# A change to a kernel

A Trainium2 kernel in raw Bass. Each change is traced through the code before it is run; then its result is given, and at the end why.

## The inputs

From the reference program:

~~~python
kernel_name = 'mk_seq_postln_d1_jaxref_r8_88bb48'
~~~

The reference program's inputs, by name, type and shape:

~~~text
L0_attn_X: float32 [8, 256, 256]
L0_attn_ln_g: float32 [256]
L0_attn_ln_b: float32 [256]
L0_attn_Wq: float32 [256, 256]
L0_attn_bq: float32 [256]
L0_attn_Wk: float32 [256, 256]
L0_attn_bk: float32 [256]
L0_attn_Wv: float32 [256, 256]
L0_attn_bv: float32 [256]
L0_attn_Wo: float32 [256, 256]
L0_attn_bo: float32 [256]
L0_ffn_gate_w: float32 [64, 256]
L0_ffn_gate_up_proj: float32 [64, 256, 192]
L0_ffn_down_proj: float32 [64, 96, 256]
L0_ffn_shared_gate_w: float32 [192, 256]
L0_ffn_shared_up_w: float32 [192, 256]
L0_ffn_shared_down_w: float32 [256, 192]
~~~

## The kernel

This version passes the check below. Parts that the changes do not touch are left out, as marked.

~~~python
from contextlib import ExitStack
import numpy as np
import concourse.bass as bass
from concourse import mybir
ALU = mybir.AluOpType
ACT = mybir.ActivationFunctionType
AX = mybir.AxisListType.X
F32 = mybir.dt.float32
BF16 = mybir.dt.bfloat16
U32 = mybir.dt.uint32
P = 128
D = 256
KD = D // P
NB = 8
S = 256
TILES = S // P
NT = NB * TILES
T = NB * S
NH = 16
# ... lines 20 to 22 left out
TOPK = 6
CAP = 64
FI = 96
# ... lines 26 to 31 stand in the diff
STACK = 6 * DH
NEGMAX = 3
MASKED = -1e30
SENT = 2
C_PROB = D
C_SENT = C_PROB + E
C_SLOT = C_SENT + SENT
# ... lines 39 to 44 stand in the diff
RRING = 3
def moe_block_kernel(nc, io):
    with ExitStack() as ctx:
        def sb(name, shape, dt=F32):
            return ctx.enter_context(nc.sbuf_tensor(name, shape, dt))
        def sem(name):
            return ctx.enter_context(nc.semaphore(name))
        def sems(name, n):
            return [sem(f"{name}{i}") for i in range(n)]
        def dram(name, shape, dt=F32):
            return nc.dram_tensor(name, shape, dt, kind="Internal").ap()
# ... lines 56 to 67 stand in the diff
        wq = sb("wq", [P, KD, D])
        wk = sb("wk", [P, KD, D])
        wv = sb("wv", [P, KD, D])
        wo = sb("wo", [P, NH // 4, D])
# ... lines 72 to 77 left out
        bias3 = sb("bias3", [3, 2, D], BF16)
        x_all = sb("x_all", [P, NT, D])
# ... lines 80 to 87 left out
        qs = sb("qs", [STACK + NEGMAX, 2, NH, S], BF16)
        ks = sb("ks", [STACK + NEGMAX, 2, NH, S], BF16)
# ... lines 90 to 94 left out
        probs = sb("probs", [P, 2, 3 * 512])
        rowsum = sb("rowsum", [P, S])
        rinv = sb("rinv", [P, S])
        oT = sb("oT", [P, NH // 4, S])
# ... lines 99 to 103 left out
        row = sb("row", [P, 2, TILES, ROW])
# ... lines 105 to 117 left out
        slot_idx = sb("slot_idx", [P, 2, TILES, 8], U32)
# ... lines 119 to 121 left out
        zeros = sb("zeros", [P, 4 * ROW])
# ... lines 123 to 131 left out
        dest_idx = sb("dest_idx", [P, GRING], U32)
        stats3 = sb("stats3", [P, 2, 6])
        mv3 = sb("mv3", [P, 2, 2])
        ve3 = sb("ve3", [P, 2])
# ... lines 136 to 143 stand in the diff
        result = rest[:]
        weights_flat = wgu[:].rearrange("p n e k i -> p (n e k i)")
        routed = weights_flat[:, 0:RRING * TOPK * D].rearrange("p (c j d) -> p c j d", c=RRING, j=TOPK)
        y = weights_flat[:, RRING * TOPK * D:(RRING * TOPK + 4) * D].rearrange("p (c d) -> p c d", c=4)
        psM = [ctx.enter_context(nc.psum_tensor(f"psM{i}", [P, 512], F32)) for i in range(2)]
        psE = [ctx.enter_context(nc.psum_tensor(f"psE{i}", [P, 512], F32)) for i in range(2)]
        psO = [ctx.enter_context(nc.psum_tensor(f"psO{i}", [P, 512], F32)) for i in range(2)]
        psG = [ctx.enter_context(nc.psum_tensor(f"psG{i}", [P, 512], F32)) for i in range(2)]
        wq_in = sem("wq_in")
        wkv_in = sem("wkv_in")
        weights_in = sem("weights_in")
        small_in = sem("small_in")
        bias3_in = sem("bias3_in")
        filled = sem("filled")
        x_in = sems("x_in", 3)
        consts = sem("consts")
        pool_step = sem("pool_step")
# ... lines 161 to 172 left out
        rest_done = sem("rest_done")
# ... lines 174 to 176 left out
        vs_done = sem("vs_done")
        parts_out = sems("parts_out", 2)
        stack_in = sems("stack_in", 2)
# ... lines 180 to 182 left out
        negmaxT_ps = sem("negmaxT_ps")
        negmaxT_done = sem("negmaxT_done")
# ... lines 185 to 191 stand in the diff
        oT_done = sem("oT_done")
        wo_ps = sem("wo_ps")
# ... lines 194 to 198 left out
        x1_done = sem("x1_done")
# ... lines 200 to 203 left out
        hraw_done = sem("hraw_done")
        route_step = sem("route_step")
# ... lines 206 to 212 stand in the diff
        hT_ps = sem("hT_ps")
# ... lines 214 to 220 stand in the diff
        wexp_in = sems("wexp_in", WRING)
        gT_ps = sem("gT_ps")
# ... lines 223 to 245 left out
        def count(b, per, k):
            it, c = b
            v = per * c + k
            return v if it is None else it * (2 * per) + v
        def count_half(b, per, k):
            it, c = b
            v = per * (c // 2) + k
            return v if it is None else it * per + v
        def wait(eng, s, value):
            if isinstance(value, int) and value <= 0:
                return
            eng.wait_ge(s, value)
        def wait_alone(eng, s, value):
            if isinstance(value, int) and value <= 0:
                return
            eng.wait_ge(s, value)
            if not isinstance(value, int):
                eng.nop(nofuse=True)
        def later(b, n):
            return (b[0], b[1] + n)
        def par(b):
# ... lines 267 to 290 stand in the diff
            with eng.Fori(0, NPAIR // WRING - 2) as it:
                for c in range(WRING, 2 * WRING):
                    step((it, c))
            for c in range(NPAIR - WRING, NPAIR):
                step((None, c))
        def nth(p, per, k):
            it, c = p
            v = per * c + k
            return v if it is None else it * (WRING * per) + v
        def nth_slot(p, ring, per, k):
            it, c = p
# ... lines 302 to 305 left out
        def _(sp):
# ... lines 307 to 323 left out
            def stack(b):
# ... lines 325 to 331 left out
                for m in range(2):
                    heads = slice(HH * m, HH * m + HH)
                    for part, (c0, n) in enumerate(COPIES):
                        sp.dma_start(qs[DH * c0:DH * (c0 + n), par(b), heads, :],
                                     src[m, 0:DH * n]).then_inc(stack_in[par(b)], 16)
                        sp.dma_start(ks[DH * c0:DH * (c0 + n), par(b), heads, :],
                                     src[2 + m, DH * part:DH * (part + 1)].unsqueeze(0).broadcast_to(
                                         (n, DH, HH * S))).then_inc(stack_in[par(b)], 16)
            def negmax_rows(b):
                wait_alone(sp, negmaxT_done, count(b, 1, 1))
# ... lines 342 to 370 stand in the diff
            def load_pair(p):
                c = p[1] % GRING
                wait_alone(sp, eo_low, nth(p, 1, 1 - GRING))
                wait_alone(sp, eo_high, nth(p, 1, 1 - GRING))
                wait_alone(sp, dest_done, nth(p, 1, 1 - GRING))
                sp.dma_start(gx[:, c], slot_rows[:, bass.ds(nth(p, 1, 0), 1)].rearrange(
# ... lines 377 to 407 left out
        def _(pool):
            g = nc.gpsimd
            g.memset(zeros[:], 0.0).then_inc(pool_step, 1)
            g.memset(ident[:], 0.0).then_inc(pool_step, 1)
            g.memset(before[:], 1.0).then_inc(pool_step, 1)
# ... lines 413 to 425 stand in the diff
                   allow_small_or_imprecise_dtypes=True).then_inc(consts, 1)
            for i in range(2):
                g.iota(row[:, i, :, C_DEST:C_DEST + 8], [[TOPK * P, TILES], [1, 8]],
                       base=1 + (i - 2) * TOPK * S, channel_multiplier=TOPK,
# ... lines 430 to 436 stand in the diff
                for e in range(2):
                    pool.dma_start(wgu[:, p, e], gu_rows[p, :, e]).then_inc(wexp_first, 16)
                pool.dma_start(wdn[:, p], dn_rows[p]).then_inc(wexp_first, 16)
            flat = routed_d.rearrange("(p n) d -> p (n d)", p=P)
            blank = 4 * D
            per_part = T * TOPK // P * D
# ... lines 443 to 449 stand in the diff
                wait(pool, ve1_done, count(b, 1, 1))
                g.tensor_tensor(rstd1[:], ve1[:], neg_half[:], ALU.pow).then_inc(rstd1_done, 1)
            def power_mid(b):
                wait_alone(pool, mv2_done, count(b, TILES, TILES))
# ... lines 454 to 494 stand in the diff
                wait_alone(pool, eo_high, nth(p, 1, 1))
                wait_alone(pool, dest_done, nth(p, 1, 1))
                g.indirect_dma_start(out=routed_d, out_offset=bass.IndirectOffsetOnAxis(
                    ap=dest_idx[:, c:c + 1], axis=0), in_=eo[:, c], in_offset=None,
                    bounds_check=T * TOPK - 1, oob_is_err=False).then_inc(eo_out[c], 16)
            pair_steps(pool, scatter)
            for n in range(NT):
                i = n % 2
                pool.wait_ge(mv3_done, n + 1)
                g.tensor_scalar(ve3[:, i:i + 1], mv3[:, i, 1:2], EPS, None, ALU.add).then_inc(ve3_done, 1)
# ... lines 505 to 508 left out
        def _(act):
# ... lines 510 to 517 left out
            def split_qk(b):
                if b[0] is None and b[1] == 0:
                    act.wait_ge(setup_v, 4)
                before_b = later(b, -1)
                if before_b[0] is not None or before_b[1] >= 0:
                    wait(act, parts_out[par(before_b)], count_half(before_b, 16, 16))
                for i in range(2):
                    wait(act, qk_ps, count(b, 2, i + 1))
                    for m in range(2):
                        s.activation(parts[:, 2 * i + m, 0], psG[1 - i][:, m * S:(m + 1) * S], ACT.Identity,
                                     bias=cols[:, 4 + 2 * i + m:5 + 2 * i + m]).then_inc(part1_done, 1)
                    wait(act, rest_done, count(b, 4, 2 * i + 2))
                    s.copy(parts[:, 2 * i:2 * i + 2, 1], rest[:, 2 * i:2 * i + 2]).then_inc(part2_done, 1)
            def values(b):
                wait(act, v_ps, count(b, 1, 1))
                wait(act, pv_ps, count(b, 4, -4))
                s.copy(vs[:, par(b), :, :, 0:DH],
                       psG[1][:].rearrange("p (t h d) -> p t h d", t=TILES, h=NH)).then_inc(vs_done, 1)
            def exponents(b):
                for u in range(12):
                    grp, j = divmod(u, 3)
# ... lines 539 to 543 left out
            def negmax_out(b):
                wait(act, negmaxT_ps, count(b, 1, 1))
                prev = later(b, -1)
                if prev[0] is not None or prev[1] >= 0:
                    wait(act, negmax_in[par(prev)], count_half(prev, 48, 48))
                s.copy(negmaxT[:], psG[1][0:3 * NH, 0:S // 2].bitcast(BF16)).then_inc(negmaxT_done, 1)
            def x1T_out(b):
                wait(act, x1T_ps, count(b, 1, 1))
                wait(act, gate_ps, count(b, 2, 0))
                s.copy(x1T[:].rearrange("p k t -> p (k t)"), psG[0][:]).then_inc(x1T_done, 1)
            def gate_out(b):
                for t in range(TILES):
                    wait(act, gate_ps, count(b, 2, t + 1))
                    wait(act, route_step, count(b, ROUTE_STEPS, 0))
# ... lines 558 to 581 stand in the diff
                s.activation(h_gate[:, t], hraw[:, bass.ds(tile_of(b, t), 1), 0:SI].rearrange("p o n -> p (o n)"),
                             ACT.Silu).then_inc(h_silu, 1)
            def shared_T(b, t):
                wait(act, hT_ps, count(b, TILES, t + 1))
                wait(act, sd_ps, count(b, TILES, t - 1))
                s.copy(hT[:, t].rearrange("p c q -> p (c q)"), psM[t][0:FI, 0:2 * P]).then_inc(hT_done, 1)
# ... lines 588 to 622 left out
        def _(dve):
# ... lines 624 to 628 left out
            v.memset(row[:, :, :, C_SENT:C_SENT + SENT], 2.0).then_inc(rank_read, 1)
# ... lines 630 to 636 left out
            v.tensor_copy(bias_part[:, 1], rest_row).then_inc(bias_split, 1)
            dve.wait_ge(bias_split, 3)
# ... lines 639 to 645 stand in the diff
            def x_tiles(b, t=None):
# ... lines 647 to 659 stand in the diff
                    v.tensor_scalar(xn[:, t], x_tiles(b, t), mv1[:, t, 0:1], rstd1[:, t:t + 1],
                                    ALU.subtract, ALU.mult).then_inc(xn_done, 1)
            def split_qk(b):
                for i in range(2):
                    for m in range(2):
                        mm = 2 * i + m
                        wait(dve, part1_done, count(b, 4, 2 * i + 2))
                        v.scalar_tensor_tensor(rest[:, mm], psG[1 - i][:, m * S:(m + 1) * S],
                                               cols[:, 4 + mm:5 + mm], parts[:, mm, 0], ALU.add,
                                               ALU.subtract).then_inc(rest_done, 1)
                    wait(dve, part2_done, count(b, 2, i + 1))
                    two = slice(2 * i, 2 * i + 2)
                    v.tensor_tensor(parts[:, two, 2], rest[:, two], parts[:, two, 1],
                                    ALU.subtract).then_inc(part3_done, 1)
            def maxima(b, lo, hi):
                for u in range(lo, hi):
                    wait(dve, peak_ps, count(b, 12, u + 1))
                    if u < 4:
                        out, src = negmax[:, 0, 4 * u:4 * u + 4], psM[u % 2][:].rearrange("p (h k) -> p h k", h=4)
                    else:
                        w = u - 4
                        out, src = negmax[:, 1, 2 * w:2 * w + 2], psM[u % 2][:].rearrange("p (h k) -> p h k", h=2)
                    v.tensor_reduce(out, src, AX, ALU.max, negate=True).then_inc(peak_read, 1)
# ... lines 683 to 704 left out
            def norm_mid(b):
                wait(dve, wo_ps, count(b, 1, 1))
                v.tensor_tensor(z[:], psG[0][:].rearrange("p (t d) -> p t d", t=TILES), x_tiles(b),
                                ALU.add).then_inc(z_done, 1)
# ... lines 709 to 712 left out
                for t in range(TILES):
# ... lines 714 to 727 stand in the diff
                    wait_alone(dve, route_step, count(b, ROUTE_STEPS, done[0]))
# ... lines 729 to 734 stand in the diff
                                      ALU.subtract))
                wait(dve, lexp_done, count(b, 1, 1))
                chained(v.reduce_sum(lsum[:], lexp[:], AX))
                chained(v.reciprocal(linv[:], lsum[:]))
                chained(v.tensor_tensor(r[:, :, C_PROB:C_PROB + E], lexp[:],
                                        linv[:].unsqueeze(2).broadcast_to((P, TILES, E)), ALU.mult))
                loose(v.max(top8[:, 0], r[:, 0, C_PROB:C_SENT + SENT]))
                chained(v.max(top8[:, 1], r[:, 1, C_PROB:C_SENT + SENT]))
                loose(v.match_replace(left[:, 0], top8[:, 0], r[:, 0, C_PROB:C_SENT + SENT], -1.0))
# ... lines 744 to 749 stand in the diff
                v.tensor_tensor(slot[:], rank, slot_base[:], ALU.add).then_inc(rank_read, 1)
                wait_alone(dve, rank_read, count(b, 1, 2))
                loose(v.tensor_tensor(earlier[:, 0], earlier[:, 1], chosen[:, 1], ALU.add))
                chained(v.tensor_tensor(slot[:], slot[:], kept[:], ALU.mult))
                loose(v.max(r[:, 0, C_SLOT:C_SLOT + 8], slot[:, 0]))
                chained(v.max(r[:, 1, C_SLOT:C_SLOT + 8], slot[:, 1]))
# ... lines 756 to 783 stand in the diff
                v.tensor_tensor(h[:, t], h_gate[:, t],
# ... lines 785 to 794 stand in the diff
                wait_alone(dve, slots_in[c], nth_slot(p, GRING, 16, 16))
                v.tensor_scalar(own_slot[:], own_slot[:], float(P), None, ALU.add).then_inc(dest_step, 1)
                wait_alone(dve, dest_step, nth(p, 3, 1))
                v.scalar_tensor_tensor(match[:], gx[:, c, C_SLOT:C_SLOT + 8], own_slot[:], gx[:, c, C_DEST:C_DEST + 8],
# ... lines 799 to 802 left out
                wait_alone(dve, eo_out[c], nth_slot(p, GRING, 16, 0))
# ... lines 804 to 838 left out
            for n in range(NT):
# ... lines 840 to 845 left out
                v.tensor_tensor(y[:, n % 4], psE[i][:, 0:D], half_sum[:, i], ALU.add).then_inc(y_done, 1)
# ... lines 847 to 852 left out
            shift(NT - 1)
# ... lines 854 to 860 stand in the diff
                wait(pe, hraw_done, count(b, TILES, -2 * TILES))
                for k in range(KD):
                    for t in range(TILES):
                        ins = nc.tensor.transpose(psG[0][:, k * S + t * P:k * S + (t + 1) * P],
                                                  xn[:, t, k * P:(k + 1) * P], ident[:])
                ins.then_inc(xT_ps, 1)
            def project(b):
                if b[0] is None and b[1] == 0:
                    pe.wait_ge(setup_v, 6)
                    pe.wait_ge(wkv_in, 32)
                    pe.wait_ge(bias3_in, 48)
                wait(pe, xnT_done, count(b, KD, KD))
# ... lines 873 to 879 stand in the diff
                        for k in range(KD):
# ... lines 881 to 887 stand in the diff
                           start=k == 0, stop=False)
                    ins = mm(psG[1][:, t * D:(t + 1) * D], ones_bf[0:3, :], bias3[:, 0], start=False, stop=True)
                ins.then_inc(v_ps, 1)
            def peak(b, lo, hi):
                i = par(b)
                if lo == 0:
                    wait(pe, stack_in[i], count_half(b, 16 * 12, 16 * 12))
                for u in range(lo, hi):
                    wait(pe, peak_read, count(b, 12, u - 1))
                    bank = psM[u % 2]
                    if u < 4:
                        for j in range(4):
                            mm(bank[:, j * P:(j + 1) * P], qs[0:STACK, i, 4 * u + j, 0:P],
                               ks[0:STACK, i, 4 * u + j, 0:P], start=j == 0, stop=False, skip_group_check=True)
                        out, mask = bank[:].rearrange("p (h k) -> p h k", h=4), (P, 4, P)
                    else:
                        for j in range(2):
                            mm(bank[:, j * S:(j + 1) * S], qs[0:STACK, i, 2 * (u - 4) + j, P:S],
                               ks[0:STACK, i, 2 * (u - 4) + j, :], start=j == 0, stop=False,
                               skip_group_check=True)
# ... lines 908 to 918 stand in the diff
                ins.then_inc(negmaxT_ps, 1)
            def scores(b, u):
                i = par(b)
                grp, j = divmod(u, 3)
                if u == 0:
                    wait(pe, negmax_in[i], count_half(b, 48, 48))
                wait(pe, exp_done, count(b, 12, max(u - 1, 0)))
# ... lines 926 to 939 stand in the diff
                       start=True, stop=False, skip_group_check=True)
                for j in range(4):
                    ins = mm(bank[32 * j:32 * j + 32, P:S], vs[:, i, 1, 4 * grp + j],
# ... lines 943 to 1008 stand in the diff
                wait(pe, h_done, count(b, TILES, t + 1))
                wait(pe, hT_done, count(b, TILES, t - 1))
                for c in range(2):
                    ins = nc.tensor.transpose(psM[t][0:FI, c * P:(c + 1) * P], h[:, t, c * FI:(c + 1) * FI],
                                              ident[:])
                ins.then_inc(hT_ps, 1)
            def shared_down(b, t):
                wait(pe, hT_done, count(b, TILES, t + 1))
                wait(pe, sh_done, count(b, TILES, t - 1))
                for c in range(2):
                    ins = mm(psE[t][:, 0:D], hT[:, t, c], wsd[:, c], start=c == 0, stop=c == 1)
# ... lines 1020 to 1027 left out
            def rows_T(p):
# ... lines 1029 to 1031 left out
                for k in range(KD):
                    ins = nc.tensor.transpose(psG[i][:, k * P:(k + 1) * P], gx[:, c, k * P:(k + 1) * P], ident[:])
                ins.then_inc(gT_ps, 1)
            def gate_up(p):
# ... lines 1036 to 1039 left out
                for k in range(KD):
                    for e in range(2):
                        ins = mm(psO[i][CAP * e:CAP * (e + 1), 0:2 * FI], gxT[:, i, k, CAP * e:CAP * (e + 1)],
# ... lines 1043 to 1111 left out
~~~

## The check

Each version is built for the chip and then run in the instruction-level simulator with its race detector on. The run must end, and the outputs must be finite and agree with the reference within bounds. A version can fail by a data race, a semaphore race, a deadlock, NaN or inf, wrong values, a read of memory that it has not written, or a refusal by the build. The simulator fills memory that was never written with NaN and refuses most reads of bytes that still belong to an earlier tile.

## Change 1, to the kernel above

~~~diff
--- before.py
+++ after.py
@@ -26,6 +26,7 @@
 SI = 2 * FI
 NSLOT = E * CAP
 NPAIR = E // 2
+CLEARS = NSLOT // P // 8
 EPS = 1e-5
 Q_SCALE = DH ** -0.5
 COPIES = ((0, 3), (3, 2), (5, 1))
@@ -39,6 +40,7 @@
 C_DEST = C_SLOT + 8
 ROW = C_DEST + 8
 AWAY = 65536.0
+CHOOSE_STEPS = 11
 ROUTE_STEPS = 18
 WRING = 8
 GRING = 4
@@ -56,12 +58,12 @@
         parts_d = dram("parts_d", (2, 4, 3, P, S), BF16)
         slots_d = dram("slots_d", (NSLOT, ROW))
         routed_d = dram("routed_d", (T * TOPK, D))
-        x1_d = dram("x1_d", (T, D))
         ident = sb("ident", [P, P])
         ident_bf = sb("ident_bf", [P, P], BF16)
         before = sb("before", [P, P], BF16)
         ones_bf = sb("ones_bf", [P, P], BF16)
         upper = sb("upper", [P, P], BF16)
+        lower = sb("lower", [P, P], BF16)
         slot_base = sb("slot_base", [P, TILES, E])
         neg_half = sb("neg_half", [P, TILES])
         own_slot = sb("own_slot", [P, 1])
@@ -136,8 +138,7 @@
         rstd3 = sb("rstd3", [P, 4])
         shift3 = sb("shift3", [P, 2])
         attend_flat = probs[:].rearrange("p a b -> p (a b)")
-        x1_again = attend_flat[:, 0:2 * TILES * D].rearrange("p (i t d) -> p i t d", i=2, t=TILES)
-        gx = attend_flat[:, 2 * TILES * D:2 * TILES * D + GRING * ROW].rearrange("p (c r) -> p c r", c=GRING)
+        gx = attend_flat[:, 0:GRING * ROW].rearrange("p (c r) -> p c r", c=GRING)
         eo = oT[:]
         gxT = z[:].rearrange("p i (k q) -> p i k q", k=KD)
         half_sum = xn[:]
@@ -185,7 +186,6 @@
         negmax_in = sems("negmax_in", 2)
         score_ps = sem("score_ps")
         exp_done = sem("exp_done")
-        masked = sem("masked")
         pv_ps = sem("pv_ps")
         rowsum_done = sem("rowsum_done")
         rinv_done = sem("rinv_done")
@@ -206,7 +206,7 @@
         lexp_done = sem("lexp_done")
         rank_ps = sem("rank_ps")
         rank_read = sem("rank_read")
-        x1_out = sems("x1_out", 2)
+        x1_kept = sem("x1_kept")
         sent = sems("sent", 2)
         h_silu = sem("h_silu")
         h_done = sem("h_done")
@@ -214,7 +214,6 @@
         hT_done = sem("hT_done")
         sd_ps = sem("sd_ps")
         sh_done = sem("sh_done")
-        x1_back = sems("x1_back", 2)
         dest_cols = sem("dest_cols")
         slots_in = sems("slots_in", GRING)
         wexp_first = sem("wexp_first")
@@ -267,24 +266,34 @@
             return b[1] % 2
         def tile_of(b, t):
             return count(b, TILES, t)
-        def steps(eng, step):
-            step((None, 0), None, None)
-            step((None, 1), (None, 0), None)
-            with eng.Fori(0, (NB - 2) // 2) as it:
-                for s in range(2):
-                    step((it, 2 + s), (it, 1 + s), (it, s))
-            step(None, (None, NB - 1), (None, NB - 2))
-            step(None, None, (None, NB - 1))
-        def tile_steps(eng, *parts_of_step):
+        def run(eng, step):
+            def at(it, i):
+                step(*[(it, b) if 0 <= b < NB else None for b in (i + 1, i, i - 1, i - 2, i + 2)])
+            for i in range(-1, 2):
+                at(None, i)
+            with eng.Fori(0, 2) as it:
+                for i in range(2, 4):
+                    at(it, i)
+            for i in range(NB - 2, NB + 2):
+                at(None, i)
+        def tile_steps(eng, first, second):
+            def ahead(b, t):
+                first(*((b, 1) if t == 0 else (later(b, 1), 0)))
+                second(b, t)
+            first((None, 0), 0)
             for c in range(2):
                 for t in range(TILES):
-                    for f in parts_of_step:
-                        f((None, c), t)
-            with eng.Fori(0, NB // 2 - 1) as it:
+                    ahead((None, c), t)
+            with eng.Fori(0, NB // 2 - 2) as it:
                 for c in (2, 3):
                     for t in range(TILES):
-                        for f in parts_of_step:
-                            f((it, c), t)
+                        ahead((it, c), t)
+            for c in range(NB - 2, NB):
+                for t in range(TILES):
+                    if (c, t) == (NB - 1, TILES - 1):
+                        second((None, c), t)
+                    else:
+                        ahead((None, c), t)
         def pair_steps(eng, step):
             for c in range(WRING):
                 step((None, c))
@@ -342,29 +351,14 @@
                 for c in range(3):
                     sp.dma_start(qs[STACK + c:STACK + c + 1, par(b)],
                                  negmaxT[NH * c:NH * (c + 1), :]).then_inc(negmax_in[par(b)], 16)
-            x1_rows = x1_d.rearrange("(b t p) d -> b p t d", t=TILES, p=P)
-            def keep_x1(b):
-                wait_alone(sp, x1_done, count(b, TILES, TILES))
-                sp.dma_start(x1_rows[bass.ds(count(b, 1, 0), 1)].rearrange("o p t d -> p (o t) d"),
-                             row[:, par(b), :, 0:D]).then_inc(x1_out[par(b)], 16)
-            def step(f, m, a):
+            def step(f, m, a, r, n):
                 if f:
                     stack(f)
                 if m:
                     negmax_rows(m)
-                if a:
-                    keep_x1(a)
-            steps(sp, step)
+            run(sp, step)
             for i in range(2):
-                sp.wait_ge(x1_out[i], 16 * NB // 2)
-            def load_x1(b, t):
-                if t == 0:
-                    wait_alone(sp, sh_done, count(b, TILES, -TILES))
-                    sp.dma_start(x1_again[:, par(b)], x1_rows[bass.ds(count(b, 1, 0), 1)].rearrange(
-                        "o p t d -> p (o t) d")).then_inc(x1_back[par(b)], 16)
-            tile_steps(sp, load_x1)
-            for i in range(2):
-                sp.wait_ge(sent[i], 16 * 6 * TILES * NB // 2)
+                sp.wait_ge(sent[i], 16 * CLEARS + 16 * 6 * TILES * NB // 2)
             slot_rows = slots_d.rearrange("(n p) r -> p n r", p=P)
             gu_rows = io["gate_up"].rearrange("(n e) (k p) i -> n p e k i", e=2, p=P)
             dn_rows = io["down"].rearrange("(n e) i d -> n i e d", e=2)
@@ -413,13 +407,16 @@
             g.memset(upper[:], 0.0).then_inc(pool_step, 1)
             g.memset(neg_half[:], -0.5).then_inc(consts, 1)
             g.memset(ones_bf[:], 1.0).then_inc(consts, 1)
-            pool.wait_ge(pool_step, 4)
+            g.memset(lower[:], 0.0).then_inc(pool_step, 1)
+            pool.wait_ge(pool_step, 5)
             g.affine_select(ident[:], ident[:], [[-1, P]], ALU.not_equal, 1.0, base=0,
                             channel_multiplier=1).then_inc(consts, 1)
             g.affine_select(before[:], before[:], [[1, P]], ALU.is_gt, 0.0, base=0,
                             channel_multiplier=-1).then_inc(consts, 1)
             g.affine_select(upper[:], upper[:], [[-1, P]], ALU.is_ge, MASKED, base=0,
                             channel_multiplier=1).then_inc(consts, 1)
+            g.affine_select(lower[:], lower[:], [[1, P]], ALU.is_ge, MASKED, base=0,
+                            channel_multiplier=-1).then_inc(consts, 1)
             g.iota(slot_base[:], [[0, TILES], [CAP, E]], base=1, channel_multiplier=0,
                    allow_small_or_imprecise_dtypes=True).then_inc(consts, 1)
             g.iota(own_slot[:], [[0, 1]], base=1 - P, channel_multiplier=1,
@@ -430,7 +427,7 @@
                        allow_small_or_imprecise_dtypes=True).then_inc(consts, 1)
             flat = slots_d.rearrange("(p n) r -> p (n r)", p=P)
             for i in range(NSLOT // P // 4):
-                pool.dma_start(flat[:, i * 4 * ROW:(i + 1) * 4 * ROW], zeros[:]).then_inc(filled, 16)
+                pool.dma_start(flat[:, i * 4 * ROW:(i + 1) * 4 * ROW], zeros[:]).then_inc(sent[i % 2], 16)
             gu_rows = io["gate_up"].rearrange("(n e) (k p) i -> n p e k i", e=2, p=P)
             dn_rows = io["down"].rearrange("(n e) i d -> n i e d", e=2)
             for p in range(WRING):
@@ -443,7 +440,7 @@
             for lo in range(0, per_part, 12 * blank):
                 pool.dma_start(flat[:, lo:lo + 12 * blank].rearrange("p (n w) -> p n w", w=blank),
                                zeros[:, 0:blank].unsqueeze(1).broadcast_to((P, 12, blank))).then_inc(filled, 16)
-            fills = NSLOT // P // 4 + per_part // (12 * blank)
+            fills = per_part // (12 * blank)
             def power_in(b):
                 wait_alone(pool, mv1_done, count(b, TILES, TILES))
                 g.tensor_scalar(ve1[:], mv1[:, :, 1], EPS, None, ALU.add).then_inc(ve1_done, 1)
@@ -454,41 +451,34 @@
                 g.tensor_scalar(ve2[:], mv2[:, :, 1], EPS, None, ALU.add).then_inc(ve2_done, 1)
                 wait(pool, ve2_done, count(b, 1, 1))
                 g.tensor_tensor(rstd2[:], ve2[:], neg_half[:], ALU.pow).then_inc(rstd2_done, 1)
-            def mask(b, grp):
-                cols_ = probs[:, grp % 2]
-                wait_alone(pool, exp_done, count(b, 12, 3 * grp + 2))
-                v = cols_[:, 0:1024].rearrange("p (h q) -> p h q", h=4)[:, :, 0:P]
-                g.affine_select(v, v, [[0, 4], [1, P]], ALU.is_ge, 0.0, base=0,
-                                channel_multiplier=-1).then_inc(masked, 1)
-                wait_alone(pool, exp_done, count(b, 12, 3 * grp + 3))
-                v = cols_[:, 1024:1536].rearrange("p (h q) -> p h q", h=4)
-                g.affine_select(v, v, [[0, 4], [1, P]], ALU.is_ge, 0.0, base=0,
-                                channel_multiplier=-1).then_inc(masked, 1)
-            def dispatch(b):
-                wait_alone(pool, sent[par(b)], count_half(b, 16 * 6 * TILES, 0))
-                wait_alone(pool, x1_done, count(b, TILES, TILES))
-                dest = row[:, par(b), :, C_DEST:C_DEST + 8]
-                g.tensor_scalar(dest, dest, float(2 * TOPK * S), None, ALU.add).then_inc(dest_cols, 1)
-                wait_alone(pool, dest_cols, count(b, 1, 1))
-                wait_alone(pool, route_step, count(b, ROUTE_STEPS, ROUTE_STEPS))
-                for t in range(TILES):
-                    for j in range(TOPK):
-                        g.indirect_dma_start(
-                            out=slots_d, out_offset=bass.IndirectOffsetOnAxis(
-                                ap=slot_idx[:, par(b), t, j:j + 1], axis=0),
-                            in_=row[:, par(b), t, :], in_offset=None, bounds_check=NSLOT - 1,
-                            oob_is_err=False).then_inc(sent[par(b)], 16)
-            def step(f, m, a):
-                if f:
-                    power_in(f)
-                if m and m[0] is None and m[1] == 0:
-                    pool.wait_ge(filled, 16 * fills)
-                if a:
-                    for grp in range(4):
-                        mask(a, grp)
+            def dispatch(b, t):
+                if t == 0:
+                    wait_alone(pool, sent[par(b)], count_half(b, 16 * 6 * TILES, 16 * CLEARS))
+                    dest = row[:, par(b), :, C_DEST:C_DEST + 8]
+                    g.tensor_scalar(dest, dest, float(2 * TOPK * S), None, ALU.add).then_inc(dest_cols, 1)
+                    wait_alone(pool, dest_cols, count(b, 1, 1))
+                    wait_alone(pool, x1_done, count(b, TILES, TILES))
+                    wait_alone(pool, route_step, count(b, ROUTE_STEPS, ROUTE_STEPS))
+                for j in range(TOPK):
+                    g.indirect_dma_start(
+                        out=slots_d, out_offset=bass.IndirectOffsetOnAxis(
+                            ap=slot_idx[:, par(b), t, j:j + 1], axis=0),
+                        in_=row[:, par(b), t, :], in_offset=None, bounds_check=NSLOT - 1,
+                        oob_is_err=False).then_inc(sent[par(b)], 16)
+            def step(f, m, a, r, n):
+                if r:
+                    dispatch(r, 0)
+                if a:
                     power_mid(a)
-                    dispatch(a)
-            steps(pool, step)
+                if r:
+                    dispatch(r, 1)
+                if n:
+                    power_in(n)
+            power_in((None, 0))
+            for i in range(2):
+                pool.wait_ge(sent[i], 16 * CLEARS)
+            run(pool, step)
+            pool.wait_ge(filled, 16 * fills)
             def scatter(p):
                 c = p[1] % GRING
                 wait_alone(pool, eo_low, nth(p, 1, 1))
@@ -558,24 +548,31 @@
                     s.copy(logits[:, t], psG[1 - t][:, 0:E]).then_inc(logits_done, 1)
                     s.copy(hraw[:, bass.ds(tile_of(b, t), 1)].rearrange("p o n -> p (o n)"),
                            psG[1 - t][:, E:E + 2 * SI]).then_inc(hraw_done, 1)
+            def keep_x1(b):
+                wait(act, x1_done, count(b, TILES, TILES))
+                s.copy(x_all[:, bass.ds(tile_of(b, 0), TILES)], row[:, par(b), :, 0:D]).then_inc(x1_kept, 1)
             def router_exp(b):
                 wait(act, route_step, count(b, ROUTE_STEPS, 2))
                 s.activation(lexp[:], lexp[:], ACT.Exp).then_inc(lexp_done, 1)
-            def step(f, m, a):
+            def step(f, m, a, r, n):
                 if f:
                     transpose_out(f)
+                if r:
+                    router_exp(r)
+                if f:
+                    split_qk(f)
                 if a:
                     exponents(a)
                 if f:
-                    split_qk(f)
                     values(f)
+                if a:
+                    x1T_out(a)
+                    gate_out(a)
                 if m:
                     negmax_out(m)
                 if a:
-                    x1T_out(a)
-                    gate_out(a)
-                    router_exp(a)
-            steps(act, step)
+                    keep_x1(a)
+            run(act, step)
             act.wait_ge(hraw_done, NT)
             def shared(b, t):
                 wait(act, h_done, count(b, TILES, t - 1))
@@ -639,7 +636,7 @@
             v.tensor_tensor(rest_row, rest_row, bias_part[:, 1], ALU.subtract).then_inc(bias_split, 1)
             dve.wait_ge(bias_split, 4)
             v.tensor_copy(bias_part[:, 2], rest_row).then_inc(bias_split, 1)
-            dve.wait_ge(consts, 9)
+            dve.wait_ge(consts, 10)
             v.tensor_copy(ident_bf[:], ident[:]).then_inc(setup_v, 1)
             dve.wait_ge(wq_in, 16)
             v.tensor_scalar(wq[:], wq[:], Q_SCALE, None, ALU.mult).then_inc(setup_v, 1)
@@ -647,13 +644,14 @@
                 if t is None:
                     return x_all[:, bass.ds(tile_of(b, 0), TILES)]
                 return x_all[:, bass.ds(tile_of(b, t), 1)].rearrange("p o d -> p (o d)")
-            def norm_in(b):
+            def stats_in(b):
                 wait(dve, x_in[min(b[1], 2)], 16)
                 for t in range(TILES):
                     v.bn_stats(stats1[:, t], x_tiles(b, t)).then_inc(stats1_done, 1)
                 wait_alone(dve, stats1_done, count(b, TILES, TILES))
                 for t in range(TILES):
                     v.bn_aggr(mv1[:, t], stats1[:, t]).then_inc(mv1_done, 1)
+            def norm_in(b):
                 wait(dve, rstd1_done, count(b, 1, 1))
                 wait(dve, xT_ps, count(b, 1, 0))
                 for t in range(TILES):
@@ -714,14 +712,12 @@
                     v.bn_aggr(mv2[:, t], stats2[:, t]).then_inc(mv2_done, 1)
             def norm_mid_end(b):
                 wait(dve, rstd2_done, count(b, 1, 1))
-                wait(dve, sent[par(b)], count_half(b, 16 * 6 * TILES, 0))
-                wait(dve, x1_out[par(b)], count_half(b, 16, 0))
+                wait(dve, sent[par(b)], count_half(b, 16 * 6 * TILES, 16 * CLEARS))
+                wait(dve, x1_kept, count(b, 1, -1))
                 for t in range(TILES):
                     v.tensor_scalar(row[:, par(b), t, 0:D], z[:, t], mv2[:, t, 0:1], rstd2[:, t:t + 1],
                                     ALU.subtract, ALU.mult).then_inc(x1_done, 1)
-            def route(b):
-                r = row[:, par(b)]
-                done = [0]
+            def route_signals(b, done):
                 def chained(ins):
                     done[0] += 1
                     ins.then_inc(route_step, 1)
@@ -729,6 +725,10 @@
                 def loose(ins):
                     done[0] += 1
                     ins.then_inc(route_step, 1)
+                return chained, loose
+            def choose(b):
+                r = row[:, par(b)]
+                chained, loose = route_signals(b, [0])
                 wait(dve, logits_done, count(b, TILES, TILES))
                 chained(v.reduce_max(lmax[:], logits[:], AX))
                 loose(v.tensor_tensor(lexp[:], logits[:], lmax[:].unsqueeze(2).broadcast_to((P, TILES, E)),
@@ -744,6 +744,9 @@
                 chained(v.match_replace(left[:, 1], top8[:, 1], r[:, 1, C_PROB:C_SENT + SENT], -1.0))
                 chained(v.tensor_scalar(chosen[:], left[:, :, 0:E], 0.0, None, ALU.is_lt))
                 loose(v.tensor_tensor(earlier[:, 1], earlier[:, 0], chosen[:, 0], ALU.add))
+            def place(b):
+                r = row[:, par(b)]
+                chained, loose = route_signals(b, [CHOOSE_STEPS])
                 wait(dve, rank_ps, count(b, 1, 1))
                 rank = psG[1][:, 0:TILES * E].rearrange("p (t e) -> p t e", t=TILES)
                 loose(v.scalar_tensor_tensor(kept[:], rank, float(CAP), chosen[:], ALU.is_lt, ALU.mult))
@@ -756,28 +759,36 @@
                 chained(v.tensor_scalar(away[:], r[:, :, C_SLOT:C_SLOT + 8], 0.0, AWAY, ALU.is_equal, ALU.mult))
                 loose(v.scalar_tensor_tensor(slot_idx[:, par(b)], r[:, :, C_SLOT:C_SLOT + 8], -1.0, away[:],
                                              ALU.add, ALU.add))
-                assert done[0] == ROUTE_STEPS
-            def step(f, m, a):
+            def step(f, m, a, r, n):
                 if f:
                     norm_in(f)
+                if r:
+                    choose(r)
+                if f:
+                    split_qk(f)
+                if r:
+                    place(r)
                 if a:
                     for grp in range(4):
                         normalise(a, grp)
-                if f:
-                    split_qk(f)
                 if m:
                     maxima(m, 0, 6)
                 if a:
                     norm_mid(a)
                 if m:
-                    maxima(m, 6, 12)
+                    maxima(m, 6, 9)
+                if a:
+                    norm_mid_end(a)
+                if m:
+                    maxima(m, 9, 12)
                     negmax_split(m)
-                if a:
-                    norm_mid_end(a)
-                    route(a)
+                if n:
+                    stats_in(n)
+            stats_in((None, 0))
             dve.wait_ge(route_init, 1)
             dve.wait_ge(rank_read, 1)
-            steps(dve, step)
+            run(dve, step)
+            dve.wait_ge(x1_kept, NB)
             def shared(b, t):
                 wait(dve, h_silu, count(b, TILES, t + 1))
                 wait(dve, hT_ps, count(b, TILES, t - 1))
@@ -785,10 +796,8 @@
                                 hraw[:, bass.ds(tile_of(b, t), 1), SI:2 * SI].rearrange("p o n -> p (o n)"),
                                 ALU.mult).then_inc(h_done, 1)
             def shared_out(b, t):
-                if t == 0:
-                    wait(dve, x1_back[par(b)], count_half(b, 16, 16))
                 wait(dve, sd_ps, count(b, TILES, t + 1))
-                v.tensor_tensor(x_tiles(b, t), psE[t][:, 0:D], x1_again[:, par(b), t], ALU.add).then_inc(sh_done, 1)
+                v.tensor_tensor(x_tiles(b, t), psE[t][:, 0:D], x_tiles(b, t), ALU.add).then_inc(sh_done, 1)
             tile_steps(dve, shared, shared_out)
             def destinations(p):
                 c = p[1] % GRING
@@ -854,7 +863,7 @@
         @block.tensor
         def _(pe):
             mm = nc.tensor.matmul
-            pe.wait_ge(consts, 9)
+            pe.wait_ge(consts, 10)
             def transpose_in(b):
                 wait(pe, xn_done, count(b, TILES, TILES))
                 wait(pe, rest_done, count(b, 4, 0))
@@ -873,7 +882,6 @@
                 for i, (w, bank) in enumerate(((wq, psG[1]), (wk, psG[0]))):
                     if i == 0:
                         wait(pe, negmaxT_done, count(b, 1, -1))
-                        wait(pe, rank_read, count(b, 1, -1))
                         if b[0] is None and b[1] == 1:
                             pe.wait_ge(vs_done, 1)
                     for m in range(2):
@@ -881,7 +889,10 @@
                             ins = mm(bank[:, m * S:(m + 1) * S], w[:, k, m * P:(m + 1) * P], xnT[:, k],
                                      start=k == 0, stop=k == KD - 1)
                     ins.then_inc(qk_ps, 1)
+            def values(b, r):
                 wait(pe, rest_done, count(b, 4, 2))
+                if r:
+                    wait(pe, rank_read, count(r, 1, 2))
                 for t in range(TILES):
                     for k in range(KD):
                         mm(psG[1][:, t * D:(t + 1) * D], xnT[:, k, t * P:(t + 1) * P], wv[:, k],
@@ -908,11 +919,12 @@
                         out, mask = bank[:].rearrange("p (h k) -> p h k", h=2)[:, :, P:S], (P, 2, P)
                     mm(out, ident_bf[:], upper[:].unsqueeze(1).broadcast_to(mask), start=False, stop=True,
                        skip_group_check=True).then_inc(peak_ps, 1)
-            def negmax_T(b, f):
+            def negmax_T(b, a, f):
                 wait_alone(pe, negmax_step, count(b, 4, 4))
-                if f:
+                if a:
+                    wait_alone(pe, hraw_done, count(a, TILES, 1))
+                elif f:
                     wait_alone(pe, vs_done, count(f, 1, 1))
-                wait_alone(pe, rank_read, count(b, 1, 0))
                 for t in range(TILES):
                     ins = nc.tensor.transpose(psG[1][0:3 * NH, t * P // 2:(t + 1) * P // 2].bitcast(BF16),
                                               negmax_part[:, t].rearrange("p c h -> p (c h)"), ident_bf[:])
@@ -926,14 +938,16 @@
                 for n in range(2 if j < 2 else 4):
                     h_, width, q0 = (4 * grp + 2 * j + n, S, 0) if j < 2 else (4 * grp + n, P, P)
                     keys = slice(0, P) if j < 2 else slice(P, S)
-                    ins = mm(psE[u % 2][:, n * width:(n + 1) * width], ks[:, i, h_, keys], qs[:, i, h_, q0:S],
-                             start=True, stop=True)
-                ins.then_inc(score_ps, 1)
+                    mm(psE[u % 2][:, n * width:(n + 1) * width], ks[:, i, h_, keys], qs[:, i, h_, q0:S],
+                       start=n == 0, stop=False, skip_group_check=True)
+                out = psE[u % 2][:].rearrange("p (h q) -> p h q", h=2 if j < 2 else 4)[:, :, 0:P]
+                mm(out, ident_bf[:], lower[:].unsqueeze(1).broadcast_to((P, 2 if j < 2 else 4, P)), start=False,
+                   stop=True, skip_group_check=True).then_inc(score_ps, 1)
             def weighted(b, grp):
                 i, bank = par(b), psO[grp % 2]
                 if grp == 0:
                     wait(pe, vs_done, count(b, 1, 1))
-                wait(pe, masked, count(b, 8, 2 * grp + 2))
+                wait(pe, exp_done, count(b, 12, 3 * grp + 3))
                 wait(pe, oT_done, count(b, 4, max(grp - 1, 0)))
                 for j in range(4):
                     mm(bank[32 * j:32 * j + 32, 0:S], vs[:, i, 0, 4 * grp + j], probs[:, grp % 2, j * S:(j + 1) * S],
@@ -943,66 +957,86 @@
                              probs[:, grp % 2, 1024 + j * P:1024 + (j + 1) * P], start=False, stop=True,
                              skip_group_check=True)
                 ins.then_inc(pv_ps, 1)
-            def attend(b):
-                for u in range(12):
-                    scores(b, u)
-                    if u in (4, 7, 10):
-                        weighted(b, (u - 4) // 3)
-                weighted(b, 3)
-            def out_project(b, f):
-                if b[0] is None and b[1] == 0:
-                    pe.wait_ge(weights_in, 16 * 6)
-                wait(pe, oT_done, count(b, 4, 4))
-                if f:
-                    wait(pe, rest_done, count(f, 4, 4))
-                wait(pe, hraw_done, count(b, TILES, 0))
-                for t in range(TILES):
-                    out = psG[0][:, t * D:(t + 1) * D]
-                    for grp in range(4):
-                        mm(out, oT[:, grp, t * P:(t + 1) * P], wo[:, grp], start=grp == 0, stop=False)
-                    ins = mm(out, ones_bf[0:3, :], bias3[:, 1], start=False, stop=True)
-                ins.then_inc(wo_ps, 1)
-            def gate_project(b, m):
+            def out_project(b, f, t):
+                if t == 0:
+                    if b[0] is None and b[1] == 0:
+                        pe.wait_ge(weights_in, 16 * 6)
+                    wait(pe, oT_done, count(b, 4, 4))
+                    if f:
+                        wait(pe, rest_done, count(f, 4, 4))
+                    else:
+                        wait(pe, hraw_done, count(b, TILES, 0))
+                out = psG[0][:, t * D:(t + 1) * D]
+                for grp in range(4):
+                    mm(out, oT[:, grp, t * P:(t + 1) * P], wo[:, grp], start=grp == 0, stop=False)
+                ins = mm(out, ones_bf[0:3, :], bias3[:, 1], start=False, stop=True)
+                if t == TILES - 1:
+                    ins.then_inc(wo_ps, 1)
+            def x1_T(b):
                 wait(pe, x1_done, count(b, TILES, TILES))
                 for k in range(KD):
                     for t in range(TILES):
                         ins = nc.tensor.transpose(psG[0][:, k * S + t * P:k * S + (t + 1) * P],
                                                   row[:, par(b), t, k * P:(k + 1) * P], ident[:])
                 ins.then_inc(x1T_ps, 1)
+            def gate_project(b, f, r):
                 wait(pe, x1T_done, count(b, 1, 1))
-                if m:
-                    wait(pe, negmaxT_done, count(m, 1, 1))
-                wait(pe, rank_read, count(b, 1, 1))
+                if f:
+                    wait(pe, vs_done, count(f, 1, 1))
+                elif r:
+                    wait(pe, rank_read, count(r, 1, 2))
                 for t in range(TILES):
                     for k in range(KD):
                         ins = mm(psG[1 - t][:, 0:E + 2 * SI], x1T[:, k, t * P:(t + 1) * P], wgate[:, k],
                                  start=k == 0, stop=k == KD - 1)
                     ins.then_inc(gate_ps, 1)
-            def rank(b):
-                wait(pe, route_step, count(b, ROUTE_STEPS, 11))
-                wait(pe, hraw_done, count(b, TILES, 1))
+            def rank(b, f):
+                wait(pe, route_step, count(b, ROUTE_STEPS, CHOOSE_STEPS))
+                if f:
+                    wait(pe, rest_done, count(f, 4, 2))
+                else:
+                    wait(pe, negmaxT_done, min(b[1] + 2, NB))
+                    wait(pe, hraw_done, count(b, TILES, 1))
                 out = psG[1][:, 0:TILES * E]
                 mm(out, before[:], chosen[:].rearrange("p t e -> p (t e)"), start=True, stop=False)
                 mm(out, ones_bf[:], earlier[:].rearrange("p t e -> p (t e)"), start=False,
                    stop=True).then_inc(rank_ps, 1)
-            def step(f, m, a):
+            def step(f, m, a, r, n):
                 if f:
                     transpose_in(f)
-                if a:
-                    attend(a)
+                    project(f)
+                if a:
+                    scores(a, 0)
+                    scores(a, 1)
+                if r:
+                    rank(r, f)
+                if a:
+                    for u in range(2, 12):
+                        scores(a, u)
+                        if u in (4, 7, 10):
+                            weighted(a, (u - 4) // 3)
+                    weighted(a, 3)
                 if f:
-                    project(f)
+                    values(f, r)
                 if m:
-                    peak(m, 0, 6)
-                if a:
-                    out_project(a, f)
+                    peak(m, 0, 4)
+                if a:
+                    out_project(a, f, 0)
                 if m:
-                    peak(m, 6, 12)
-                    negmax_T(m, f)
-                if a:
-                    gate_project(a, m)
-                    rank(a)
-            steps(pe, step)
+                    peak(m, 4, 6)
+                if a:
+                    out_project(a, f, 1)
+                if m:
+                    peak(m, 6, 9)
+                if a:
+                    x1_T(a)
+                if m:
+                    peak(m, 9, 12)
+                if a:
+                    gate_project(a, f, r)
+                if m:
+                    negmax_T(m, a, f)
+            run(pe, step)
             pe.wait_ge(peak_read, 12 * NB)
             pe.wait_ge(exp_done, 12 * NB)
             def shared_T(b, t):
~~~

### Trace

1. Hunks in order.
   - Constants: `CLEARS`, `CHOOSE_STEPS = 11`. `x1_d` goes; `lower` [P,P] bf16 comes; `gx` moves to the start of `probs`. Semaphores `masked`, `x1_out`, `x1_back` go; `x1_kept` comes.
   - `steps` becomes `run` with roles f, m, a, r, n = i+1, i, i-1, i-2, i+2; `tile_steps` is skewed by one tile.
   - SP: x1 store and reload removed; `sent` target raised by the clears.
   - Pool: `lower` built; slot clears counted on `sent`; `mask` removed; `dispatch` split per tile.
   - ACT: new order, new `keep_x1`. DVE: `stats_in`, `choose` and `place` split out; `shared_out` in place.
   - PE: causal mask added by matmul; bank psG[1] taken in a new order.

2. Loop trips. `run` does i = -1, 0, 1, then `Fori(0, 2)` with i = 2, 3 (i = 4, 5 at it=1), then i = 6..9. f runs 0..7 at i = -1..6, m at 0..7, a at 1..8, r at 2..9, and n is 1..7 at i = -1..5, with block 0 taken before the loop. Every block gets each role once. `count` gives it*2*per + per*c + k, which continues the static values.

3. `lower`. Five memsets now raise `pool_step`, matching `pool.wait_ge(pool_step, 5)`. Its select adds one to `consts`, and both `wait_ge(consts, 10)` move from 9. Value: pattern [1,P], channel multiplier -1, kept at 0 where q - key >= 0, else -1e30. The removed select on probabilities had the same condition.

4. Does the mask matmul accumulate correctly? Scores use `start=n == 0`. By the Trainium skill's PSUM page, the start clears the bank's written bits, and later column ranges find them clear and overwrite. The mask with `start=False` then adds. Output for j<2 is [P,2,128] at columns 0:128 of each 256, and for j=2 is [P,4,128]: the regions the old mask covered. The exponential of about -1e30 is 0. `score_ps` sits on the last matmul, and `weighted` now waits for `exp_done` 12a+3grp+3, all three writes of that group. The hidden body of `exponents` is not judged.

5. psG[1], in PE order: q(f), rank(r), values(f), gate tile 0 (a), negmax_T(m).
   - q(f) waits `negmaxT_done` f-1, which covers the previous step's m = f-2. f=1 adds `vs_done` 1, since step -1 ends with values(0).
   - rank waits `rest_done` 4f+2; DVE reached that only after `part1_done` 4f+2, so ACT has read q too.
   - values waits `rank_read` r+2. The initial memset gives 1 and each `place` adds 1, so this means block r was read.
   - gate waits `vs_done` f+1. negmax_T waits `hraw_done` 2a+1, the second ACT read of tile 0.
   - Tail: i=7, r=5 waits `negmaxT_done` 7 and `hraw_done` 11; i=8 has 8 and 13; i=9 has 8 and 15. Each pair covers the preceding step's last user. Bank closed.

6. psG[0]: transpose(f), k(f), out(a), x1_T(a), gate tile 1. transpose waits `hraw_done` 2f-4, which is tile 1 of block f-3, the previous a. out waits `rest_done` 4f+4, or without f `hraw_done` 2a (12 at i=7, 14 at i=8). x1_T waits `x1_done`, which follows the z read. gate waits `x1T_done`. Ordered.

7. Can the new orders deadlock? A middle step, i=4 (f=5, m=4, a=3, r=2): DVE norm_in(5) needs rstd1, from pool's power_in at i=3. choose(2) needs logits of step 3 and router_exp(2), which ACT runs straight after transpose_out(5). split_qk(5) pairs with ACT's; place(2) needs rank, which PE issues after scores u=0,1, whose waits are `exp_done` 36 and, for u=0, `negmax_in` of block 3, raised by SP's negmax_rows(3) of step 3, all old. scores u=2 needs an exponential that ACT starts after split_qk(5), already free.
   DVE maxima 0..5, norm_mid, maxima 6..8, norm_mid_end, maxima 9..11 follow PE's peak and out order: peak u=7 needs 6 reads, available before norm_mid blocks, and peak 8 comes after `wo_ps`. rstd2 needs power_mid(3), behind dispatch(2,0), whose `route_step` completes in place(2). No cycle on printed lines; the front of `stack` is left out.

8. Routing counts. choose: max, subtract, sum, reciprocal, prob, two max, two replace, chosen, earlier = 11. place: kept, earlier, slot, two max, away, slot_idx = 7, total 18. rank waits 11. `earlier[:, 0]` is rewritten only after `rank_ps`.

9. `sent`. NSLOT//P//4 clears alternate between two semaphores. The divisibility rests on E, which is left out; E of 64, as in the input shapes, gives 8 clears, an even split. Pool waits 16*CLEARS before any scatter. Each block adds 12*16 = 192 and four blocks 768, which with the 16*CLEARS of the clears is equal to SP's target. norm_mid_end waits the same-parity total before row is rewritten, so choose, one step later, is covered. Could dispatch's dest add, now ahead of the `x1_done` wait, meet the row iota? power_in(1) already waited for `mv1_done` raised after DVE's start waits.

10. `keep_x1`. It writes x_all block a after `x1_done`, when z and the statistics of that block are finished. norm_mid_end(b) waits `x1_kept` b-1, that is block b-2, the previous user of that parity. DVE waits `x1_kept` 8 before `shared_out`, which has one PSUM and one SBUF input: legal.

11. stats_in(n) overwrites mv1 after norm_in(n-1) consumed it: DVE waits `stats1_done` of the later bn_stats before bn_aggr writes mv1, and pool's read of it was waited through `rstd1_done`. rstd1(n) is gated by `mv1_done` of n, behind those xn instructions.

12. Skewed tiles. PE T0,T1,D0,T2; DVE S0,S1,O0,S2; ACT S0,S1,T0,S2. S2 needs `h_done` 1, PE T2 needs `hT_done` 1, D2 needs `sh_done` 1: each two-tile ring reuse is waited. The loop hands over at (it,3),1 to (it,4),0, and at the end first(6,0) is already done.

13. `gx` over `probs`: SP loads after both full `sent` totals, which follow `route_step` 144 and so all weighted reads. `filled` now gates only the routed clear, waited before the first scatter into it. The 256 bytes added cannot be totalled against hidden allocations.

14. No fault found. The riskiest access is rank's write of psG[1] between q and values, closed by `wait(pe, rest_done, count(f, 4, 2))` and `wait(pe, rank_read, count(r, 1, 2))`. The forecast is a pass, with residual doubt in the left-out waits.

Verdict before the run: it passes the check (chance of passing: 83 in 100).

### Result

The version passed the check.

## Why change 1 passed

A near version deadlocked:

~~~text
DeadlockException: Deadlock detected!
simulate(): machine quiescent with 40 timeline(s) still parked — deadlock:
  core 0 I-1785: parked on SemWait { wait: SyncWait { sync_type: semaphore, id: 139, ant_name: Some("score_ps"), wait_mode: sem_ge_imm, wait_value: Some(75), wait_reg: None }, receive_overhead_ns: 8 }
  core 0 I-237: parked on SemWait { wait: SyncWait { sync_type: semaphore, id: 136, ant_name: Some("negmaxT_done"), wait_mode: sem_ge_imm, wait_value: Some(8), wait_reg: None }, receive_overhead_ns: 0 }
[cut]
~~~

From that version to this one:

~~~diff
--- before.py
+++ after.py
@@ -997,5 +997,5 @@
                 else:
                     wait(pe, negmaxT_done, min(b[1] + 2, NB))
-                    wait(pe, hraw_done, min(TILES * b[1] + 3, TILES * NB))
+                    wait(pe, hraw_done, count(b, TILES, 1))
                 out = psG[1][:, 0:TILES * E]
                 mm(out, before[:], chosen[:].rearrange("p t e -> p (t e)"), start=True, stop=False)
~~~

The version holds because every wait in `rank`'s no-`f` branch asks only for signals that earlier steps of `run` produce. The tightest case is i=7, where f is None, m=7, a=6, r=5. There `count(b, TILES, 1)` gives 2*5+1 = 11, which ACT raises after reading tile 0 of block 5; its matmuls were issued at i=6. At i=8 and i=9 the values are 13 and 15, again the preceding step's block. 11 is also enough for psG[1]: its next user, `negmax_T(6)`, is covered by `negmaxT_done` 7.

The near version asked for `min(TILES * b[1] + 3, TILES * NB)` = 13 at i=7. The 13th increment needs `gate_project(6)`, which stands after `rank(5)` in the same PE program, so PE waited for its own later instruction. The message fits: `score_ps` 75 = 12*6+3 is the third score of block 6. PE issues only `scores(a, 0)` and `scores(a, 1)` before `rank`, so 74 is the most it can reach. The `negmaxT_done` 8 waiter is likely SP's `negmax_rows(7)`; PE issues `negmax_T(7)` later in that step.

The deciding rule comes from the code: a wait on an in-order stream must not need work issued later on that stream. The part of the message shown here does not include PE's own parked wait; that wait is read from the code.

The trace in hindsight. The forecast was right. Step 5 decided it: it gives 11, 13 and 15, which together with the `negmaxT_done` values cover "the preceding step's last user"; each comes from the preceding step's gate tile 0, which recounts correctly and makes them reachable.

One gap remains: step 7 followed deadlock only through i=4, where `rank` takes the `rest_done` branch; the no-`f` branch at i=7, where the near version stopped, was not traced for reachability.

Step 4 leaves the body of `exponents` unseen, step 9 rests on unprinted E (its iota argument stands on printed lines, since both row iotas raise `consts` and DVE waits for 10 before it raises `mv1_done`), and step 13 leaves the space total open. The pass settles that the space fits and that unseen waits such as the front of `stack` cause no deadlock in the simulator. It settles nothing about the chip, which was not run.

To carry over. When a software-pipelined loop is reordered, recount each wait in the drain steps, where roles drop out and another branch is taken. The awaited count must come from work issued before the wait on that engine, yet still cover the bank's last reader.
